# A change to a kernel

A Trainium2 kernel in raw Bass. Each change is traced through the code before it is run; then its result is given, and at the end why.

## The inputs

From the reference program:

~~~python
kernel_name = 'mk_flamingo_gated_d2_seqx_r8_46d71f'
~~~

The reference program's inputs, by name, type and shape:

~~~text
x: float32 [8, 100, 256]
ctx_512: float32 [8, 1444, 64]
g_xattn: float32 [2]
g_ffn: float32 [2]
L0_xattn_Wq: float32 [256, 256]
L0_xattn_Wkv_expand: float32 [512, 64]
L0_xattn_Wout: float32 [256, 256]
L0_ffn_router_w: float32 [8, 256]
L0_ffn_gate_up_proj: float32 [8, 256, 1024]
L0_ffn_down_proj: float32 [8, 512, 256]
L0_ffn_shared_gate_w: float32 [256, 512]
L0_ffn_shared_up_w: float32 [256, 512]
L0_ffn_shared_down_w: float32 [512, 256]
L1_xattn_Wq: float32 [2048, 256]
L1_xattn_w_kc_q: float32 [16, 128, 192]
L1_xattn_w_kc_kv: float32 [16, 128, 64]
L1_xattn_W_qr: float32 [16, 192, 64]
L1_xattn_W_kr: float32 [16, 64, 64]
L1_xattn_Wo: float32 [256, 2048]
L1_ffn_ln1_w: float32 [256]
L1_ffn_ln2_w: float32 [256]
L1_ffn_Wq: float32 [256, 4096]
L1_ffn_Wk: float32 [256, 512]
L1_ffn_Wv: float32 [256, 512]
L1_ffn_Wo: float32 [4096, 256]
L1_ffn_Wr: float32 [256, 32]
L1_ffn_expert_bias: float32 [32]
L1_ffn_Wg: float32 [32, 256, 128]
L1_ffn_Wu: float32 [32, 256, 128]
L1_ffn_Wd: float32 [32, 128, 256]
L1_ffn_Wsg: float32 [256, 128]
L1_ffn_Wsu: float32 [256, 128]
L1_ffn_Wsd: float32 [128, 256]
~~~

## The kernel

This version passes the check below. Parts that the changes do not touch are left out, as marked.

~~~python
import concourse.bass as bass
from concourse import mybir
from contextlib import ExitStack
fp32 = mybir.dt.float32
fp32r = mybir.dt.float32r
bf16 = mybir.dt.bfloat16
u32 = mybir.dt.uint32
ALU = mybir.AluOpType
ACT = mybir.ActivationFunctionType
AX = mybir.AxisListType
def flamingo(nc, a, out, scratch):
    P = 128
    B, S, D = a["x"].shape
    T = B * S
    NC = D // P
    HALF = T // 2
    HB = B // 2
    SK, DC = a["ctx_512"].shape[1:]
    EPS = 1e-5
    MASKED = -1e30
    HPC = 8
    HD0 = P // HPC
    E0 = a["L0_ffn_gate_up_proj"].shape[0]
    I0 = a["L0_ffn_down_proj"].shape[1]
    SL0 = I0 // P
    H1 = a["L1_xattn_w_kc_q"].shape[0]
    QB = a["L1_xattn_w_kc_q"].shape[2]
    QH = QB // 2
    KT = 12
# ... lines 30 to 35 stand in the diff
    HG = NH2 // G2
    E1 = a["L1_ffn_Wg"].shape[0]
    U0 = B * NC
    SCALE0 = float(HD0) ** -0.5
    SCALE1 = float(P) ** -0.5
    ctx = ExitStack()
    with ctx:
        def sb(name, shape, dt=fp32, stack=ctx):
            return stack.enter_context(nc.sbuf_tensor(name, shape, dt))
        def sem(name):
            return ctx.enter_context(nc.semaphore(name))
        xT = sb("xT", [P, NC, T])
        hT = sb("hT", [P, NC, T])
        xc = sb("xc", [P, NC, T])
        sq = sb("sq", [P, NC, T])
        rstd = sb("rstd", [P, T])
        ident = sb("ident", [P, P])
# ... lines 53 to 65 left out
        PS = ctx.enter_context(nc.psum_tensor("PS", [P, 8, 512], fp32))
        st = ExitStack()
# ... lines 68 to 78 left out
        k0T = sb("k0T", [P, NC, T], stack=st)
        v0 = sb("v0", [S, B, D], stack=st)
# ... lines 81 to 87 stand in the diff
        def moe_memory(tag, stack, scaled, weighted):
            m = dict(
                wf=sb(f"{tag}_wf", [P, 4, 6, P], stack=stack),
# ... lines 91 to 106 left out
        st = ExitStack()
# ... lines 108 to 115 left out
        moe0 = moe_memory("e0", st, True, False)
        st.close()
        st = ExitStack()
# ... lines 119 to 125 stand in the diff
        wqr = sb("wqr", [QH, HI, 2, DC], stack=st2)
        wkr = sb("wkr", [DC, HI, DC], stack=st2)
# ... lines 128 to 131 left out
        wqrT = sb("wqrT", [DC, HI, 2, QH], stack=st2)
        wkrT = sb("wkrT", [DC, HI, 2, DC], stack=st2)
# ... lines 134 to 161 stand in the diff
        h1 = sb("h1", [P, NC, T], stack=st)
        R = sb("R", [P, NC, T], stack=st)
        rope2 = sb("rope2", [P, 4, S], stack=st)
        st2 = ExitStack()
        swap = sb("swap", [P, P], stack=st2)
        kr = sb("kr", [P, G2, T], stack=st2)
# ... lines 168 to 171 left out
        st3 = ExitStack()
        wk2 = sb("wk2", [P, NC, G2 * P], stack=st3)
        wv2 = sb("wv2", [P, NC, G2 * P], stack=st3)
        k2 = sb("k2", [P, G2, T], stack=st3)
# ... lines 176 to 178 left out
        st3 = ExitStack()
        qc2 = sb("qc2", [P, B, HG, S], stack=st3)
# ... lines 181 to 187 stand in the diff
        st2.close()
        lg2 = sb("lg2", [S, B, E1], stack=st)
        sc2 = sb("sc2", [S, B, E1], stack=st)
        m82 = sb("m82", [S, B, 8], stack=st)
# ... lines 192 to 197 left out
        moe1 = moe_memory("e1", st, False, True)
        st.close()
        st = ExitStack()
        otok = sb("otok", [S, B, D], stack=st)
        st.close()
        stage = sem("stage")
# ... lines 204 to 209 left out
        p0 = {k: sem(f"l0_{k}") for k in ("q", "qe", "k", "v", "kx", "o", "vz")}
        ATT = ("s", "mx", "sub", "exp", "sum", "rec", "norm", "t", "pte", "pv", "pve")
        at = {k: sem(f"att_{k}") for k in ATT}
# ... lines 213 to 215 left out
        def moe_sems(tag):
            s = {k: sem(f"{tag}_{k}") for k in ("gu", "sg", "act", "ah", "al", "d", "whi", "wlo", "hm", "hh", "hl")}
            s["ld"] = [sem(f"{tag}_ld{i}") for i in range(4)]
            s["sc"] = [sem(f"{tag}_sc{i}") for i in range(2)]
            return s
        ms0, ms1 = moe_sems("m0"), moe_sems("m1")
        ms1["aw"] = sem("m1_aw")
# ... lines 223 to 230 stand in the diff
        block = ctx.enter_context(nc.Block())
        ENG = 5
        def end_stage(eng, turn):
            eng.drain().then_inc(stage, 1)
            eng.wait_ge(stage, turn * ENG)
        ST_TR, ST_N0, ST_PROJ0, ST_ATT0, ST_OUT0, ST_N1, ST_RT0, ST_MOE0, ST_RES0, ST_N2 = range(1, 11)
        NA = H1 // HI
        ST_XA = ST_N2 + 1
        ST_XB = ST_XA + NA
# ... lines 240 to 246 left out
        def toks(b):
            return slice(b * S, (b + 1) * S)
# ... lines 249 to 263 left out
        def _(sp):
# ... lines 265 to 330 left out
            with sp.Fori(0, NA) as it:
# ... lines 332 to 335 left out
                for n in range(2):
                    sp.dma_start(wqr[:, :, n, :], wqr_d[:, hs, n, :]).then_inc(xa["ld"], 16)
                sp.dma_start(wkr[:], wkr_d[:, hs, :]).then_inc(xa["ld"], 16)
                for n in range(2):
                    sp.dma_start(woh[:, :, n, :], wo1[:, hs, n, :]).then_inc(xa["ld"], 16)
# ... lines 341 to 361 stand in the diff
            sp.dma_start(wv2[:], a["L1_ffn_Wv"].rearrange("(c p) n -> p c n", p=P)).then_inc(fs["ldk"], 16)
            sp.dma_start(swap[:], a["swap_halves"]).then_inc(fs["ldk"], 16)
            for n in range(4):
                sp.dma_start(rope2[:, n, :], a["rope_f"][n]).then_inc(fs["tab"], 16)
# ... lines 366 to 399 left out
        def _(pool):
# ... lines 401 to 421 left out
            def normalise(m, n0, u):
# ... lines 423 to 429 stand in the diff
                if u >= 4:
                    pool.wait_ge(at["pv"], u - 3)
                pool.tensor_tensor(kx[:, u % 4], k0T[:, c, None, toks(b)].to_broadcast([P, HPC, S]),
                                   hmask[:, :, None].to_broadcast([P, HPC, S]), ALU.mult).then_inc(p0["kx"], 1)
# ... lines 434 to 471 left out
            with pool.Fori(0, NA) as it:
                for u in range(2 * HI):
# ... lines 474 to 476 left out
                    pool.tensor_tensor(rr[:, u % 2, 0], rp[:, u % 2, 0], rp[:, u % 2, 1], ALU.subtract).then_inc(xa["rr"], 1)
                    pool.tensor_tensor(rr[:, u % 2, 1], rp[:, u % 2, 2], rp[:, u % 2, 3], ALU.add).then_inc(xa["rr"], 1)
                end_stage(pool, it + ST_XA)
# ... lines 480 to 500 stand in the diff
            with pool.Fori(0, G2) as it:
                pool.tensor_copy(vg[:], v2[:, :, bass.ds(it * P, P)]).then_inc(fs["vg"], 1)
# ... lines 503 to 517 left out
        def _(act):
# ... lines 519 to 525 left out
            def norm(t, src):
# ... lines 527 to 543 left out
            for b in range(0, B, 2):
                act.wait_ge(p0["v"], b // 2 + 1)
                act.activation(v0[:, b:b + 2, :], PS[0:S, b // 2, :].rearrange("p (b n) -> p b n", b=2),
                               ACT.Copy)
# ... lines 548 to 572 stand in the diff
            end_stage(act, ST_N1)
# ... lines 574 to 589 left out
            def high_act(m, ms, n, k, first, ready="aw"):
                act.wait_ge(ms[ready], n + 1)
                if not first:
                    act.wait_ge(ms["d"], n - 3)
                act.activation(m["ah"][:, k % 4], m["act"][:, k % 4], ACT.Copy).then_inc(ms["ah"], 1)
            def slices(m, ms, va, count, first, each, turn0, begin=0):
                for j in range(begin, count):
                    v = va + j
                    high_weights(m, ms, v, j % 4, turn0 + j // 4 + 1, first and j < 4, each)
                    for q in range(2):
# ... lines 600 to 606 stand in the diff
                    act.wait_ge(ms0["gu"], (ex - 1) * (2 * SL0))
                act.activation(moe0["hh"][:, slot], moe0["hs"][:], ACT.Copy).then_inc(ms0["hh"], 1)
# ... lines 609 to 615 left out
            moe0_turn(0, True)
# ... lines 617 to 622 stand in the diff
            end_stage(act, ST_N2)
            with act.Fori(0, NA) as it:
# ... lines 625 to 631 left out
                for s in range(2 * HI + 3):
# ... lines 633 to 638 left out
                    if u >= 0:
                        act.wait_ge(xa["qp"], it * (2 * HI) + u + 1)
                        dst = qs[:, (u % 2) * HB:(u % 2) * HB + HB, bass.ds(it * HI + u // 2, 1), :]
                        act.activation(dst[0:DC].rearrange("p b o s -> p (b o) s"),
                                       PS[0:DC, 6 + u % 2, 0:HALF].rearrange("p (b s) -> p b s", s=S), ACT.Copy).then_inc(xa["qhi"], 1)
                        if u >= 2:
                            act.wait_ge(xa["qst"], it * (2 * HI) + u - 1)
# ... lines 646 to 702 stand in the diff
            norm("r0", hT)
# ... lines 704 to 708 left out
            for n in range(2 * G2):
                act.wait_ge(fs["sw"], n + 1)
                act.activation(ksw[:, n // 2, half(n % 2)], PS[:, n, 0:HALF], ACT.Copy).then_inc(fs["swe"], 1)
            for b in range(B):
                act.wait_ge(fs["v"], b + 1)
# ... lines 714 to 732 stand in the diff
            act.wait_ge(ro2["lg"], 1)
            act.activation(sc2[:], PS[0:S, 0, 0:B * E1].rearrange("p (b e) -> p b e", e=E1), ACT.Sigmoid).then_inc(ro2["sig"], 1)
            act.activation(moe1["hh"][:, 0], h1[:], ACT.Copy).then_inc(ms1["hh"], 1)
# ... lines 736 to 740 left out
            with act.Fori(1, E1 // 4) as it:
                slices(moe1, ms1, it * 4, 4, False, 64, it)
# ... lines 743 to 748 stand in the diff
            end_stage(act, ST_FIN)
# ... lines 750 to 754 left out
        def _(dve):
# ... lines 756 to 760 left out
            def norm(t, src, dst, w=None):
# ... lines 762 to 786 left out
            def shift(m, n0, u):
                banks = PS[0:S, 2 * (u % 2):2 * (u % 2) + 2, 0:4 * S].rearrange("p k (h s) -> p k h s", h=4)
# ... lines 789 to 810 stand in the diff
                for c in range(NC):
# ... lines 812 to 849 left out
            def low_act(m, ms, n, k):
                dve.wait_ge(ms["ah"], n + 1)
                dve.tensor_tensor(m["al"][:, k % 4], m["act"][:, k % 4], m["ah"][:, k % 4].bitcast(fp32),
                                  ALU.subtract).then_inc(ms["al"], 1)
            def slices(m, ms, va, count, first, weighted, begin=0):
                for j in range(begin, count):
                    for q in range(2):
# ... lines 857 to 863 stand in the diff
                    dve.wait_ge(ms0["hl"], ex)
                dve.tensor_tensor(moe0["hs"][:], hT[:], moe0["sc"][:, slot:slot + 1, :].to_broadcast([P, NC, T]),
                                  ALU.mult).then_inc(ms0["hm"], 1)
# ... lines 867 to 878 left out
            with dve.Fori(1, E0 // 2 - 1) as it:
# ... lines 880 to 885 stand in the diff
            norm("n2", xT, hT)
            end_stage(dve, ST_N2)
            cosl, sinl, cosh, sinh = (ropeq[:, n, None, :].to_broadcast([QH, HB, S]) for n in range(4))
            with dve.Fori(0, NA) as it:
# ... lines 890 to 898 left out
                for u in range(2 * HI + 2):
                    if u < 2 * HI:
# ... lines 901 to 904 left out
                        lo = PS[0:QH, bl, 0:HALF].rearrange("p (b s) -> p b s", s=S)
                        hi = PS[0:QH, bl + 1, 0:HALF].rearrange("p (b s) -> p b s", s=S)
# ... lines 907 to 912 left out
                    if w >= 0:
                        dve.wait_ge(xa["qlo"], it * (2 * HI) + w + 1)
                        dst = qs[:, (w % 2) * HB:(w % 2) * HB + HB, bass.ds(it * HI + w // 2, 1), :]
                        dve.tensor_tensor(dst[DC:P].rearrange("p b o s -> p (b o) s"),
                                          PS[DC:P, 6 + w % 2, 0:HALF].rearrange("p (b s) -> p b s", s=S),
                                          qlo[DC:P, w % 2].bitcast(fp32).rearrange("p (b s) -> p b s", s=S),
# ... lines 919 to 966 stand in the diff
                    dve.scalar_tensor_tensor(dst, PS[:, c, 0:S], gates[:, 1:2], dst, ALU.mult, ALU.add)
                end_stage(dve, it + ST_XB)
# ... lines 969 to 1025 left out
            dve.tensor_tensor(moe1["hl"][:, 0], h1[:], moe1["hh"][:, 0].bitcast(fp32), ALU.subtract).then_inc(ms1["hl"], 1)
            end_stage(dve, ST_RT1)
            slices(moe1, ms1, 0, 4, True, True)
# ... lines 1029 to 1034 stand in the diff
                    n = 2 * c + h
                    dve.tensor_tensor(R[:, c, half(h)], R[:, c, half(h)], PS[:, 4 + n, 0:HALF], ALU.add).then_inc(fin, 1)
# ... lines 1037 to 1042 left out
        def _(pe):
            mm = pe.matmul
# ... lines 1045 to 1056 left out
            def norm(t, src):
# ... lines 1058 to 1086 left out
            def transpose_unit(m, n0, u):
                pe.wait_ge(at["norm"], n0 + u + 1)
                if u >= 1:
                    pe.wait_ge(at["pte"], n0 + u)
                for h in range(HPC):
                    last = pe.transpose(PS[0:S, 4 + h // 4, (h % 4) * S:(h % 4 + 1) * S], m["P"][:, u % 2, h, :], ident[0:S, 0:S])
                last.then_inc(at["t"], 1)
            def scores0(u):
# ... lines 1095 to 1098 left out
                for k in range(2):
                    bank = PS[0:S, 2 * (u % 2) + k, 0:4 * S]
# ... lines 1101 to 1104 left out
            def values0(u):
                pe.wait_ge(at["pte"], u + 1)
                if u >= 2:
                    pe.wait_ge(at["pve"], u - 1)
                for h in range(HPC):
# ... lines 1110 to 1122 stand in the diff
                    for i in range(NC):
                        last = mm(PS[:, c * 2 + h, 0:HALF], wo0T[:, i, c * P:(c + 1) * P], o0T[:, i, half(h)],
# ... lines 1125 to 1190 left out
            with pe.Fori(0, NA) as it:
# ... lines 1192 to 1214 left out
                for s in range(2 * HI + 2):
# ... lines 1216 to 1232 left out
                    if u >= 0:
# ... lines 1234 to 1237 left out
                        for c in range(2):
                            last = mm(PS[:, 6 + u % 2, 0:HALF], wp[:, u // 2, c, :], rr[:, u % 2, c], start=(c == 0), stop=(c == 1))
# ... lines 1240 to 1247 stand in the diff
                                            kr2[0:n, 4 * g + t].rearrange("p a d -> p (a d)"), ident[0:n, 0:n])
                    last.then_inc(xb["kt"], 1)
                pe.wait_ge(xb["pad"], it * 2 + 2)
# ... lines 1251 to 1297 stand in the diff
                        last = mm(PS[:, c, 0:S], w2x[:, h, c * P:(c + 1) * P], cx[:, h, :], start=(h == 0), stop=(h == H1 - 1))
                    last.then_inc(xb["pr"], 1)
# ... lines 1300 to 1319 left out
            with pe.Fori(0, G2) as it:
# ... lines 1321 to 1342 left out
                def values2(u):
                    pe.wait_ge(at["pte"], it * B + U0 + u + 1)
                    if u >= 1:
                        pe.wait_ge(at["pve"], it * B + U0 + u)
                    for k in range(2):
# ... lines 1348 to 1360 stand in the diff
                    for q in range(2):
                        for h in range(HG):
# ... lines 1363 to 1383 left out
def kernel(**inputs):
# ... lines 1385 to 1391 left out
    B, S, D = inputs["x"].shape
    SK, DC = inputs["ctx_512"].shape[1:]
# ... lines 1394 to 1414 left out
~~~

## The check

Each version is built for the chip and then run in the instruction-level simulator with its race detector on. The run must end, and the outputs must be finite and agree with the reference within bounds. A version can fail by a data race, a semaphore race, a deadlock, NaN or inf, wrong values, a read of memory that it has not written, or a refusal by the build. The simulator fills memory that was never written with NaN and refuses most reads of bytes that still belong to an earlier tile.

## Change 1, to the kernel above

~~~diff
--- before.py
+++ after.py
@@ -30,6 +30,7 @@
     KP = -(-SK // KT)
     KL = SK - (KT - 1) * KP
     SKP = SK + 2
+    HH = DC // 2
     KB = SKP // 3
     NH2 = a["L1_ffn_Wq"].shape[1] // P
     G2 = a["L1_ffn_Wk"].shape[1] // P
@@ -81,7 +82,7 @@
         kx = sb("kx", [P, 4, HPC, S], stack=st)
         vx = sb("vx", [S, 4, HPC * (P + HD0)], stack=st)
         o0T = sb("o0T", [P, NC, T], stack=st)
-        att0 = dict(D=sb("d0", [S, 2, HPC, S], stack=st), P=sb("p0", [S, 2, HPC, S], stack=st),
+        att0 = dict(D=sb("d0", [S, 3, HPC, S], stack=st), P=sb("p0", [S, 2, HPC, S], stack=st),
                     T=sb("pt0", [S, 2, HPC, S], stack=st), mx=sb("mx0", [S, 2, HPC], stack=st),
                     sm=sb("sm0", [S, 2, HPC], stack=st))
         st.close()
@@ -119,7 +120,6 @@
         HI = 4
         w2x = sb("w2x", [P, H1, D], stack=st)
         qs = sb("qs", [P, B, H1, S], fp32r, stack=st)
-        qlo = sb("qlo", [P, 2, HALF], fp32r, stack=st)
         st2 = ExitStack()
         wqh = sb("wqh", [P, HI, D], stack=st2)
         kcq = sb("kcq", [P, HI, QB], stack=st2)
@@ -134,28 +134,31 @@
         wp = sb("wp", [QH, HI, 2, P], stack=st2)
         ropeq = sb("ropeq", [QH, 4, S], stack=st2)
         qhk = sb("qhk", [P, 2, HALF], stack=st2)
+        qlo = sb("qlo", [P, 2, HALF], fp32r, stack=st2)
         rp = sb("rp", [QH, 2, 4, HALF], stack=st2)
         rr = sb("rr", [QH, 2, 2, HALF], stack=st2)
         st2.close()
         st3 = ExitStack()
-        kin = sb("kin", [KP, KT, DC], stack=st3)
-        kcos = sb("kcos", [KP, KT, DC], stack=st3)
-        ksin = sb("ksin", [KP, KT, DC], stack=st3)
-        kt1 = sb("kt1", [KP, KT, DC], stack=st3)
-        kt2 = sb("kt2", [KP, KT, DC], stack=st3)
-        kr2 = sb("kr2", [KP, KT, 2, DC], stack=st3)
+        def key_view(flat, n):
+            return flat[0:KP, n * KT * DC:(n + 1) * KT * DC].rearrange("p (t d) -> p t d", d=DC)
+        kin = key_view(rstd[:], 0)
+        kcos, ksin = (key_view(hT[:].rearrange("p c t -> p (c t)"), n) for n in range(2))
+        cx = xc[:].rearrange("p c t -> p (c t)").rearrange("p (h s) -> p h s", s=S)
+        kr2 = xc[:].rearrange("p c t -> p (c t)")[0:KP, 0:KT * 2 * DC].rearrange("p (t n d) -> p t n d", n=2, d=DC)
         kv2 = sb("kv2", [KP, KT, 2, DC], fp32r, stack=st3)
         kth = sb("kth", [P, SKP], fp32r, stack=st3)
         ktl = sb("ktl", [P, SKP], fp32r, stack=st3)
         qb = sb("qb", [P, H1, S], fp32r, stack=st3)
-        pr = sb("pr", [S, 2, SK], stack=st3)
-        nmx = sb("nmx", [S, 2], stack=st3)
-        sums = sb("sums", [S, 2, 2], stack=st3)
-        rsum = sb("rsum", [S, 2, 2], stack=st3)
-        pf = sb("pf", [KP, 2, 4, S], stack=st3)
-        pth = sb("pth", [KP, KT, 4, S], fp32r, stack=st3)
-        ptl = sb("ptl", [KP, KT, 4, S], fp32r, stack=st3)
-        cx = sb("cx", [P, H1, S], stack=st3)
+        pr_all = sb("pr", [P, 2, SK], stack=st3)
+        pr = [sq[:].rearrange("p c t -> p (c t)")[0:S, 0:SK]] + [pr_all[0:S, n] for n in range(2)]
+        kt1, kt2 = (key_view(pr_all[:].rearrange("p n k -> p (n k)"), n) for n in range(2))
+        mx3 = sb("mx3", [S, 3, 3], stack=st3)
+        nmx = sb("nmx", [S, 3], stack=st3)
+        sums = sb("sums", [S, 3, 3], stack=st3)
+        tsum = sb("tsum", [S, 3], stack=st3)
+        rsum = sb("rsum", [S, 3], stack=st3)
+        pth = sb("pth", [KP, 2, KT, 4, S], fp32r, stack=st3)
+        ptl = sb("ptl", [KP, 2, KT, 4, S], fp32r, stack=st3)
         st3.close()
         st.close()
         st = ExitStack()
@@ -181,7 +184,7 @@
         qs2 = sb("qs2", [P, B, HG, S], stack=st3)
         vg = sb("vg", [S, B, P], stack=st3)
         o2 = sb("o2", [P, HG, B, S], stack=st3)
-        att2 = dict(D=sb("d2", [S, 2, HG, S], stack=st3), P=sb("p2", [S, 2, HG, S], stack=st3),
+        att2 = dict(D=sb("d2", [S, 3, HG, S], stack=st3), P=sb("p2", [S, 2, HG, S], stack=st3),
                     T=sb("pt2", [S, 2, HG, S], stack=st3), mx=sb("mx2", [S, 2, HG], stack=st3),
                     sm=sb("sm2", [S, 2, HG], stack=st3))
         st3.close()
@@ -223,8 +226,8 @@
         ms0["aw"] = ms0["act"]
         xa = {k: sem(f"xa_{k}") for k in ("ld", "rope", "t", "te", "td", "f", "fe", "fd", "qh", "qhe", "qb", "rp", "rr", "qp",
                                           "qlo", "qhi", "qst")}
-        xb = {k: sem(f"xb_{k}") for k in ("ld", "tab", "z", "k1", "k2", "kr", "kvh", "kvl", "kt", "kth", "ktl", "pad",
-                                          "qb", "s", "mx", "ex", "sum", "rec", "nrm", "t", "pf", "ph", "pl", "pv", "cx", "pr")}
+        xb = {k: sem(f"xb_{k}") for k in ("ld", "tab", "z", "k1", "kr", "kvh", "kvl", "kt", "kth", "ktl", "pad",
+                                          "qb", "s", "m3", "mx", "ex", "sum", "rec", "nrm", "t", "ph", "pl", "pv", "cx", "pr")}
         fs = {k: sem(f"f_{k}") for k in ("ldk", "tab", "k", "sw", "swe", "v", "m",
                                          "ldq", "ldo", "vg", "q", "qc", "o")}
         fin, fo_t, fo_e, stored = sem("fin"), sem("fo_t"), sem("fo_e"), sem("stored")
@@ -341,21 +344,24 @@
                     sp.dma_start(kckv[:, :, n, :], kv_d[:, hs, :]).then_inc(xa["ld"], 16)
                 sp.drain().then_inc(stage, 1)
             sp.wait_ge(stage, (ST_XA + NA - 1) * ENG)
-            def key_tiles(t, d):
-                sp.dma_start(d[:, 0:KT - 1, :], t[0:KP * (KT - 1), :].rearrange("(t p) d -> p t d", p=KP))
             sp.wait_ge(xb["z"], 3)
             for tab, src in ((kcos, a["rope_kcos"]), (ksin, a["rope_ksin"])):
                 sp.dma_start(tab[:, 0:KT - 1, :], src[0:KP * (KT - 1), :].rearrange("(t p) d -> p t d", p=KP)).then_inc(xb["tab"], 16)
                 sp.dma_start(tab[0:KL, KT - 1, :], src[KP * (KT - 1):SK, :]).then_inc(xb["tab"], 16)
-            with sp.Fori(0, B) as it:
-                sp.wait_ge(stage, (it + ST_XB - 1) * ENG)
-                cb = a["ctx_512"][bass.ds(it, 1), :, :]
+            def load_keys(b):
+                cb = a["ctx_512"][bass.ds(b, 1), :, :]
                 sp.dma_start(kin[:, 0:KT - 1, :],
                              cb[:, 0:KP * (KT - 1), :].rearrange("o (t p) d -> p (o t) d", p=KP)).then_inc(xb["ld"], 16)
                 sp.dma_start(kin[0:KL, KT - 1, :],
                              cb[:, KP * (KT - 1):SK, :].rearrange("o p d -> p (o d)")).then_inc(xb["ld"], 16)
+            load_keys(0)
+            with sp.Fori(0, B - 1) as it:
+                sp.wait_ge(stage, (it + ST_XB - 1) * ENG)
+                sp.wait_ge(xb["kr"], it * 3 + 3)
+                load_keys(it + 1)
                 sp.drain().then_inc(stage, 1)
-            sp.wait_ge(stage, (ST_XB + B - 1) * ENG)
+            sp.wait_ge(stage, (ST_XB + B - 2) * ENG)
+            end_stage(sp, ST_XB + B - 1)
             for t in range(ST_N3, ST_KV):
                 end_stage(sp, t)
             sp.dma_start(wk2[:], a["L1_ffn_Wk"].rearrange("(c p) n -> p c n", p=P)).then_inc(fs["ldk"], 16)
@@ -423,7 +429,7 @@
                 pool.wait_ge(at["rec"], n0 + u + 1)
                 if u >= 2:
                     pool.wait_ge(at["t"], n0 + u - 1)
-                pool.tensor_tensor(m["P"][:, u % 2], m["D"][:, u % 2],
+                pool.tensor_tensor(m["P"][:, u % 2], m["D"][:, u % 3],
                                    m["sm"][:, u % 2, :, None].to_broadcast([S, HPC, S]), ALU.mult).then_inc(at["norm"], 1)
             def expand(u):
                 b, c = u // NC, u % NC
@@ -480,21 +486,14 @@
             pool.memset(kin[:], 0.0).then_inc(xb["z"], 1)
             pool.memset(kcos[:], 0.0).then_inc(xb["z"], 1)
             pool.memset(ksin[:], 0.0).then_inc(xb["z"], 1)
-            HH = DC // 2
             with pool.Fori(0, B) as it:
                 pool.tensor_copy(qb[:], qs[:, bass.ds(it, 1), :, :].rearrange("p o h s -> p (o h) s")).then_inc(xb["qb"], 1)
-                pool.wait_ge(xb["tab"], 64)
-                pool.wait_ge(xb["ld"], it * 32 + 32)
-                pool.tensor_tensor(kt1[:], kin[:], kcos[:], ALU.mult).then_inc(xb["k1"], 1)
-                pool.tensor_tensor(kt2[:, :, 0:HH], kin[:, :, HH:DC], ksin[:, :, 0:HH], ALU.mult).then_inc(xb["k2"], 1)
-                pool.tensor_tensor(kt2[:, :, HH:DC], kin[:, :, 0:HH], ksin[:, :, HH:DC], ALU.mult).then_inc(xb["k2"], 1)
-                pool.wait_ge(xb["k1"], it + 1)
-                pool.wait_ge(xb["k2"], it * 2 + 2)
-                for n in range(2):
-                    pool.tensor_tensor(kr2[:, :, n, :], kt1[:], kt2[:], ALU.add).then_inc(xb["kr"], 1)
+                pool.wait_ge(xb["kvh"], it + 1)
+                pool.tensor_tensor(kv2[:, :, 1, :], kr2[:, :, 0, :], kv2[:, :, 0, :].bitcast(fp32), ALU.subtract).then_inc(xb["kvl"], 1)
                 for h in range(H1):
                     pool.wait_ge(xb["rec"], it * H1 + h + 1)
-                    pool.tensor_tensor(pr[:, h % 2, :], pr[:, h % 2, :], rsum[:, h % 2, 1:2].to_broadcast([S, SK]), ALU.mult).then_inc(xb["nrm"], 1)
+                    pool.tensor_tensor(pr[h % 3], pr[h % 3], rsum[:, h % 3:h % 3 + 1].to_broadcast([S, SK]),
+                                       ALU.mult).then_inc(xb["nrm"], 1)
                 end_stage(pool, it + ST_XB)
             for t in range(ST_N3, ST_F):
                 end_stage(pool, t)
@@ -548,25 +547,23 @@
             end_stage(act, ST_PROJ0)
             def exps(m, n0, u, scale):
                 act.wait_ge(at["sub"], n0 + u + 1)
-                act.activation(m["D"][:, u % 2], m["D"][:, u % 2], ACT.Exp, scale=scale).then_inc(at["exp"], 1)
+                act.activation(m["D"][:, u % 3], m["D"][:, u % 3], ACT.Exp, scale=scale).then_inc(at["exp"], 1)
             def keep_transposed(m, n0, u):
                 act.wait_ge(at["t"], n0 + u + 1)
                 if u >= 2:
                     act.wait_ge(at["pv"], n0 + u - 1)
                 act.activation(m["T"][:, u % 2].rearrange("p (k h) s -> p k (h s)", k=2), PS[0:S, 4:6, 0:4 * S],
                                ACT.Copy).then_inc(at["pte"], 1)
-            for s in range(U0):
-                exps(att0, 0, s, SCALE0)
-                if s >= 1:
-                    keep_transposed(att0, 0, s - 1)
-                if s >= 2:
-                    u = s - 2
-                    act.wait_ge(at["pv"], u + 1)
-                    act.activation(o0T[:, u % NC, toks(u // NC)], PS[:, 6 + u % 2, 0:S], ACT.Copy).then_inc(at["pve"], 1)
-            keep_transposed(att0, 0, U0 - 1)
-            for u in (U0 - 2, U0 - 1):
+            def keep0(u):
                 act.wait_ge(at["pv"], u + 1)
                 act.activation(o0T[:, u % NC, toks(u // NC)], PS[:, 6 + u % 2, 0:S], ACT.Copy).then_inc(at["pve"], 1)
+            for s in range(U0 + 3):
+                if s < U0:
+                    exps(att0, 0, s, SCALE0)
+                if 2 <= s < U0 + 2:
+                    keep_transposed(att0, 0, s - 2)
+                if s >= 3:
+                    keep0(s - 3)
             end_stage(act, ST_ATT0)
             end_stage(act, ST_OUT0)
             norm("n1", None)
@@ -600,7 +597,8 @@
                         k = 2 * j + q
                         n = 2 * va + k
                         gate(m, ms, n, k, first and k < 2)
-                        high_act(m, ms, n, k, first and k < 4)
+                        if not (first and k == 0):
+                            high_act(m, ms, n - 1, (k - 1) % 8, first and k < 5)
             def scaled_high(ex, slot, first):
                 act.wait_ge(ms0["hm"], ex + 1)
                 if not first:
@@ -617,6 +615,7 @@
             with act.Fori(1, E0 // 2) as it:
                 moe0_turn(it, False)
             slices(moe0, ms0, E0 * SL0, SL0, False, 48, E0)
+            high_act(moe0, ms0, 2 * (E0 + 1) * SL0 - 1, 2 * SL0 - 1, False)
             end_stage(act, ST_MOE0)
             end_stage(act, ST_RES0)
             norm("n2", None)
@@ -646,57 +645,43 @@
                         act.activation(qlo[DC:P, u % 2], PS[DC:P, 6 + u % 2, 0:HALF], ACT.Copy).then_inc(xa["qlo"], 1)
                 end_stage(act, it + ST_XA)
             with act.Fori(0, B) as it:
-                act.wait_ge(xb["kr"], it * 2 + 2)
-                act.activation(kv2[:, :, 0, :], kr2[:, :, 0, :], ACT.Copy).then_inc(xb["kvh"], 1)
                 for g in range(3):
                     act.wait_ge(xb["kt"], it * 3 + g + 1)
                     n = 4 * KP if g < 2 else 3 * KP + KL
                     act.activation(kth[:, g * 4 * KP:g * 4 * KP + n], PS[:, g, 0:n], ACT.Copy).then_inc(xb["kth"], 1)
-                def exp_head(h):
-                    act.wait_ge(xb["mx"], it * H1 + h + 1)
-                    if h >= 2:
-                        act.wait_ge(xb["t"], it * (3 * H1) + 3 * (h - 2) + 3)
-                    bs = 3 * (h % 2)
-                    act.activation(pr[:, h % 2, 0:2 * KB].rearrange("p (g n) -> p g n", g=2), PS[0:S, bs:bs + 2, 0:KB],
-                                   ACT.Exp, bias=nmx[:, h % 2:h % 2 + 1], accum_out=sums[:, h % 2, 0:1]).then_inc(xb["ex"], 1)
-                    act.activation(pr[:, h % 2, 2 * KB:SK], PS[0:S, bs + 2, 0:KB - 2],
-                                   ACT.Exp, bias=nmx[:, h % 2:h % 2 + 1], accum_out=sums[:, h % 2, 1:2]).then_inc(xb["ex"], 1)
-                def keep_group(h, g):
+                act.activation(kv2[:, :, 0, :], kr2[:, :, 0, :], ACT.Copy).then_inc(xb["kvh"], 1)
+                def exp_part(h, g):
                     k = 3 * h + g
-                    n = k % 2
-                    act.wait_ge(xb["t"], it * (3 * H1) + k + 1)
-                    if k >= 2:
-                        act.wait_ge(xb["pl"], it * (3 * H1) + k - 1)
-                        act.wait_ge(xb["ph"], it * (3 * H1) + k - 1)
-                    if g < 2:
-                        act.activation(pf[:, n].rearrange("p t s -> p (t s)"), PS[0:KP, 6, 0:4 * S], ACT.Copy).then_inc(xb["pf"], 1)
-                    else:
-                        act.activation(pf[:, n, 0:3].rearrange("p t s -> p (t s)"), PS[0:KP, 6, 0:3 * S], ACT.Copy)
-                        act.activation(pf[0:KL, n, 3], PS[0:KL, 6, 3 * S:4 * S], ACT.Copy).then_inc(xb["pf"], 1)
+                    if g == 0:
+                        act.wait_ge(xb["mx"], it * H1 + h + 1)
+                        if h >= 3:
+                            act.wait_ge(xb["t"], it * (3 * H1) + 3 * (h - 3) + 3)
+                    n = KB if g < 2 else SK - 2 * KB
+                    act.activation(pr[h % 3][:, g * KB:g * KB + n], PS[0:S, k % 5, 0:n], ACT.Exp, bias=nmx[:, h % 3:h % 3 + 1],
+                                   accum_out=sums[:, h % 3, g:g + 1]).then_inc(xb["ex"], 1)
                 def high_group(h, g):
                     k = 3 * h + g
-                    n = k % 2
-                    act.wait_ge(xb["pf"], it * (3 * H1) + k + 1)
-                    if h % 4 == 0 and h >= 4 and g == 0:
-                        act.wait_ge(xb["pv"], it * (H1 // 4) + h // 4)
+                    bank = PS[:, 5 + k % 2, 0:4 * S]
+                    act.wait_ge(xb["t"], it * (3 * H1) + k + 1)
+                    if h % 4 == 0 and h >= 8 and g == 0:
+                        act.wait_ge(xb["pv"], it * (H1 // 4) + h // 4 - 1)
+                    p = pth[:, (h // 4) % 2, 4 * g:4 * g + 4, h % 4, :]
                     if g < 2:
-                        act.activation(pth[:, 4 * g:4 * g + 4, h % 4, :], pf[:, n], ACT.Copy).then_inc(xb["ph"], 1)
+                        act.activation(p, bank[0:KP].rearrange("p (t s) -> p t s", s=S), ACT.Copy).then_inc(xb["ph"], 1)
                     else:
-                        act.activation(pth[:, 8:11, h % 4, :], pf[:, n, 0:3], ACT.Copy)
-                        act.activation(pth[0:KL, 11, h % 4, :], pf[0:KL, n, 3], ACT.Copy).then_inc(xb["ph"], 1)
-                def keep_context(q):
-                    act.wait_ge(xb["pv"], it * (H1 // 4) + q + 1)
-                    act.activation(cx[:, 4 * q:4 * q + 4, :].rearrange("p h s -> p (h s)"), PS[:, 7, 0:4 * S],
-                                   ACT.Copy).then_inc(xb["cx"], 1)
-                exp_head(0)
-                for h in range(H1):
-                    if h + 1 < H1:
-                        exp_head(h + 1)
+                        act.activation(p[:, 0:3], bank[0:KP, 0:3 * S].rearrange("p (t s) -> p t s", s=S), ACT.Copy)
+                        act.activation(p[0:KL, 3], bank[0:KL, 3 * S:4 * S], ACT.Copy).then_inc(xb["ph"], 1)
+                for h in range(-2, H1 + 5):
+                    if h >= 8 and h % 4 == 0:
+                        q = h // 4 - 2
+                        act.wait_ge(xb["pv"], it * (H1 // 4) + q + 1)
+                        act.activation(cx[:, 4 * q:4 * q + 4, :].rearrange("p h s -> p (h s)"), PS[:, 7, 0:4 * S],
+                                       ACT.Copy).then_inc(xb["cx"], 1)
                     for g in range(3):
-                        keep_group(h, g)
-                        high_group(h, g)
-                    if h % 4 == 3:
-                        keep_context(h // 4)
+                        if 0 <= h < H1:
+                            high_group(h, g)
+                        if h + 2 < H1:
+                            exp_part(h + 2, g)
                 end_stage(act, it + ST_XB)
             norm("n3", None)
             end_stage(act, ST_N3)
@@ -714,19 +699,16 @@
                 act.activation(v2[:, b, :], PS[0:S, b, :], ACT.Copy)
             end_stage(act, ST_KR)
             with act.Fori(0, G2) as it:
-                for s in range(B):
-                    exps(att2, it * B + U0, s, SCALE1)
-                    if s >= 1:
-                        keep_transposed(att2, it * B + U0, s - 1)
-                    if s >= 2:
-                        act.wait_ge(at["pv"], it * B + U0 + s - 1)
-                        act.activation(o2[:, :, s - 2, :].rearrange("p (k h) s -> p k h s", k=2),
+                for s in range(B + 3):
+                    if s < B:
+                        exps(att2, it * B + U0, s, SCALE1)
+                    if 2 <= s < B + 2:
+                        keep_transposed(att2, it * B + U0, s - 2)
+                    if s >= 3:
+                        u = s - 3
+                        act.wait_ge(at["pv"], it * B + U0 + u + 1)
+                        act.activation(o2[:, :, u, :].rearrange("p (k h) s -> p k h s", k=2),
                                        PS[:, 6:8, 0:4 * S].rearrange("p k (h s) -> p k h s", h=4), ACT.Copy).then_inc(at["pve"], 1)
-                keep_transposed(att2, it * B + U0, B - 1)
-                for u in (B - 2, B - 1):
-                    act.wait_ge(at["pv"], it * B + U0 + u + 1)
-                    act.activation(o2[:, :, u, :].rearrange("p (k h) s -> p k h s", k=2),
-                                   PS[:, 6:8, 0:4 * S].rearrange("p k (h s) -> p k h s", h=4), ACT.Copy).then_inc(at["pve"], 1)
                 end_stage(act, it + ST_F)
             norm("r1", R)
             end_stage(act, ST_R1)
@@ -743,6 +725,8 @@
             act.wait_ge(ms1["ld"][0], (E1 // 4) * 64 + 48)
             high_weights(moe1, ms1, E1, 0, E1 // 4, False, 64)
             for k in range(2):
+                if k == 0:
+                    high_act(moe1, ms1, 2 * E1 - 1, 7, False)
                 gate(moe1, ms1, 2 * E1 + k, k, False)
                 high_act(moe1, ms1, 2 * E1 + k, k, False, "act")
             end_stage(act, ST_MOE1)
@@ -789,22 +773,22 @@
                 dve.wait_ge(at["s"], n0 + u + 1)
                 dve.tensor_reduce(m["mx"][:, u % 2].rearrange("p (k h) -> p k h", k=2), banks, AX.X, ALU.max).then_inc(at["mx"], 1)
                 dve.wait_ge(at["mx"], n0 + u + 1)
-                if u >= 2:
-                    dve.wait_ge(at["norm"], n0 + u - 1)
-                dve.tensor_tensor(m["D"][:, u % 2].rearrange("p (k h) s -> p k h s", k=2), banks,
+                if u >= 3:
+                    dve.wait_ge(at["norm"], n0 + u - 2)
+                dve.tensor_tensor(m["D"][:, u % 3].rearrange("p (k h) s -> p k h s", k=2), banks,
                                   m["mx"][:, u % 2].rearrange("p (k h) -> p k h", k=2)[:, :, :, None].to_broadcast([S, 2, 4, S]),
                                   ALU.subtract).then_inc(at["sub"], 1)
             def inverse_sum(m, n0, u):
                 dve.wait_ge(at["exp"], n0 + u + 1)
-                dve.tensor_reduce(m["mx"][:, u % 2], m["D"][:, u % 2], AX.X, ALU.add).then_inc(at["sum"], 1)
+                dve.tensor_reduce(m["mx"][:, u % 2], m["D"][:, u % 3], AX.X, ALU.add).then_inc(at["sum"], 1)
                 dve.wait_ge(at["sum"], n0 + u + 1)
                 dve.reciprocal(m["sm"][:, u % 2], m["mx"][:, u % 2]).then_inc(at["rec"], 1)
             def softmax_units(m, n0, count):
                 for s in range(count + 1):
+                    if s >= 1:
+                        inverse_sum(m, n0, s - 1)
                     if s < count:
                         shift(m, n0, s)
-                    if s >= 1:
-                        inverse_sum(m, n0, s - 1)
             softmax_units(att0, 0, B * NC)
             end_stage(dve, ST_ATT0)
             def residual(done, base, gcol):
@@ -857,7 +841,8 @@
                         k = 2 * j + q
                         n = 2 * va + k
                         product(m, ms, n, k, first and k < 4, j % 4 if weighted else None, q)
-                        low_act(m, ms, n, k)
+                        if not (first and k == 0):
+                            low_act(m, ms, n - 1, (k - 1) % 8)
             def scale_tokens(ex, slot, first, turn):
                 dve.wait_ge(ms0["sc"][slot], turn * 16)
                 if not first:
@@ -880,6 +865,7 @@
                 moe0_turn(it, False)
             moe0_turn(E0 // 2 - 1, False, last=True)
             slices(moe0, ms0, E0 * SL0, SL0, False, False)
+            low_act(moe0, ms0, 2 * (E0 + 1) * SL0 - 1, 2 * SL0 - 1)
             end_stage(dve, ST_MOE0)
             residual(None, 4, 2)
             end_stage(dve, ST_RES0)
@@ -919,48 +905,64 @@
                                           ALU.subtract).then_inc(xa["qst"], 1)
                 end_stage(dve, it + ST_XA)
             with dve.Fori(0, B) as it:
-                dve.wait_ge(xb["kvh"], it + 1)
-                dve.tensor_tensor(kv2[:, :, 1, :], kr2[:, :, 0, :], kv2[:, :, 0, :].bitcast(fp32), ALU.subtract).then_inc(xb["kvl"], 1)
+                dve.wait_ge(xb["ld"], it * 32 + 32)
+                dve.wait_ge(xb["tab"], 64)
+                dve.tensor_tensor(kt1[:], kin[:], kcos[:], ALU.mult).then_inc(xb["k1"], 1)
+                dve.tensor_tensor(kt2[:, :, 0:HH], kin[:, :, HH:DC], ksin[:, :, 0:HH], ALU.mult).then_inc(xb["k1"], 1)
+                dve.tensor_tensor(kt2[:, :, HH:DC], kin[:, :, 0:HH], ksin[:, :, HH:DC], ALU.mult).then_inc(xb["k1"], 1)
+                dve.wait_ge(xb["k1"], it * 3 + 3)
+                for g in range(3):
+                    tl = slice(4 * g, 4 * g + 4)
+                    dve.tensor_tensor(kr2[:, tl], kt1[:, tl, None, :].to_broadcast([KP, 4, 2, DC]),
+                                      kt2[:, tl, None, :].to_broadcast([KP, 4, 2, DC]), ALU.add).then_inc(xb["kr"], 1)
                 for g in range(3):
                     dve.wait_ge(xb["kth"], it * 3 + g + 1)
                     n = 4 * KP if g < 2 else 3 * KP + KL
                     cols = slice(g * 4 * KP, g * 4 * KP + n)
                     dve.tensor_tensor(ktl[:, cols], PS[:, g, 0:n], kth[:, cols].bitcast(fp32), ALU.subtract).then_inc(xb["ktl"], 1)
-                dve.wait_ge(xb["ktl"], it * 3 + 1)
-                dve.tensor_copy(kth[:, SK:SKP], kth[:, 0:2]).then_inc(xb["pad"], 1)
-                dve.tensor_copy(ktl[:, SK:SKP], ktl[:, 0:2]).then_inc(xb["pad"], 1)
+                    if g == 0:
+                        dve.wait_ge(xb["ktl"], it * 3 + 1)
+                        dve.tensor_copy(kth[:, SK:SKP], kth[:, 0:2]).then_inc(xb["pad"], 1)
+                        dve.tensor_copy(ktl[:, SK:SKP], ktl[:, 0:2]).then_inc(xb["pad"], 1)
+                def inverse(h):
+                    dve.wait_ge(xb["ex"], it * (3 * H1) + 3 * h + 3)
+                    if h >= 3:
+                        dve.wait_ge(xb["nrm"], it * H1 + h - 2)
+                    dve.tensor_reduce(tsum[:, h % 3:h % 3 + 1], sums[:, h % 3], AX.X, ALU.add).then_inc(xb["sum"], 1)
+                    dve.wait_ge(xb["sum"], it * H1 + h + 1)
+                    dve.reciprocal(rsum[:, h % 3:h % 3 + 1], tsum[:, h % 3:h % 3 + 1]).then_inc(xb["rec"], 1)
+                def maximum_part(h, g):
+                    k = 3 * h + g
+                    dve.wait_ge(xb["s"], it * (3 * H1) + k + 1)
+                    dve.tensor_reduce(mx3[:, h % 3, g:g + 1], PS[0:S, k % 5, 0:KB], AX.X, ALU.max).then_inc(xb["m3"], 1)
                 def maximum(h):
-                    bs = 3 * (h % 2)
-                    dve.wait_ge(xb["s"], it * H1 + h + 1)
-                    if h >= 2:
-                        dve.wait_ge(xb["ex"], it * (2 * H1) + 2 * h - 2)
-                    dve.tensor_reduce(nmx[:, h % 2:h % 2 + 1], PS[0:S, bs:bs + 3, 0:KB], AX.XY, ALU.max, negate=True).then_inc(xb["mx"], 1)
-                def inverse(h):
-                    dve.wait_ge(xb["ex"], it * (2 * H1) + 2 * h + 2)
-                    if h >= 2:
-                        dve.wait_ge(xb["nrm"], it * H1 + h - 1)
-                    dve.tensor_tensor(rsum[:, h % 2, 0:1], sums[:, h % 2, 0:1], sums[:, h % 2, 1:2], ALU.add).then_inc(xb["sum"], 1)
-                    dve.wait_ge(xb["sum"], it * H1 + h + 1)
-                    dve.reciprocal(rsum[:, h % 2, 1:2], rsum[:, h % 2, 0:1]).then_inc(xb["rec"], 1)
+                    dve.wait_ge(xb["m3"], it * (3 * H1) + 3 * h + 3)
+                    if h >= 3:
+                        dve.wait_ge(xb["ex"], it * (3 * H1) + 3 * (h - 3) + 3)
+                    dve.tensor_reduce(nmx[:, h % 3:h % 3 + 1], mx3[:, h % 3], AX.X, ALU.max, negate=True).then_inc(xb["mx"], 1)
                 def low_group(h, g):
                     k = 3 * h + g
-                    n = k % 2
+                    bank = PS[:, 5 + k % 2, 0:4 * S]
+                    lo, hi = (t[:, (h // 4) % 2, 4 * g:4 * g + 4, h % 4, :] for t in (ptl, pth))
                     dve.wait_ge(xb["ph"], it * (3 * H1) + k + 1)
                     if g < 2:
-                        dve.tensor_tensor(ptl[:, 4 * g:4 * g + 4, h % 4, :], pf[:, n], pth[:, 4 * g:4 * g + 4, h % 4, :].bitcast(fp32),
+                        dve.tensor_tensor(lo, bank[0:KP].rearrange("p (t s) -> p t s", s=S), hi.bitcast(fp32),
                                           ALU.subtract).then_inc(xb["pl"], 1)
                     else:
-                        dve.tensor_tensor(ptl[:, 8:11, h % 4, :], pf[:, n, 0:3], pth[:, 8:11, h % 4, :].bitcast(fp32), ALU.subtract)
-                        dve.tensor_tensor(ptl[0:KL, 11, h % 4, :], pf[0:KL, n, 3], pth[0:KL, 11, h % 4, :].bitcast(fp32),
+                        dve.tensor_tensor(lo[:, 0:3], bank[0:KP, 0:3 * S].rearrange("p (t s) -> p t s", s=S),
+                                          hi[:, 0:3].bitcast(fp32), ALU.subtract)
+                        dve.tensor_tensor(lo[0:KL, 3], bank[0:KL, 3 * S:4 * S], hi[0:KL, 3].bitcast(fp32),
                                           ALU.subtract).then_inc(xb["pl"], 1)
-                maximum(0)
-                inverse(0)
-                for h in range(H1):
-                    if h + 1 < H1:
-                        maximum(h + 1)
+                for h in range(-3, H1):
+                    if 0 <= h + 1 < H1:
                         inverse(h + 1)
                     for g in range(3):
-                        low_group(h, g)
+                        if h + 3 < H1:
+                            maximum_part(h + 3, g)
+                        if h >= 0:
+                            low_group(h, g)
+                    if h + 3 < H1:
+                        maximum(h + 3)
                 for c in range(NC):
                     dve.wait_ge(xb["pr"], it * NC + c + 1)
                     dst = xT[:, c, bass.ds(it * S, S)]
@@ -1029,6 +1031,7 @@
             with dve.Fori(1, E1 // 4) as it:
                 slices(moe1, ms1, it * 4, 4, False, True)
             slices(moe1, ms1, E1, 1, False, False)
+            low_act(moe1, ms1, 2 * E1 + 1, 1)
             end_stage(dve, ST_MOE1)
             for c in range(NC):
                 for h in range(2):
@@ -1110,13 +1113,13 @@
                     last = mm(PS[:, 6 + u % 2, 0:S], vx[:, u % 4, h * P:(h + 1) * P], att0["T"][:, u % 2, h, :],
                               start=(h == 0), stop=(h == HPC - 1))
                 last.then_inc(at["pv"], 1)
-            for s in range(U0 + 2):
+            for s in range(U0 + 3):
                 if s < U0:
                     scores0(s)
-                if s >= 2:
-                    values0(s - 2)
-                if 1 <= s <= U0:
-                    transpose_unit(att0, 0, s - 1)
+                if s >= 3:
+                    values0(s - 3)
+                if 2 <= s < U0 + 2:
+                    transpose_unit(att0, 0, s - 2)
             end_stage(pe, ST_ATT0)
             for c in range(NC):
                 for h in range(2):
@@ -1240,8 +1243,8 @@
                         last.then_inc(xa["qp"], 1)
                 end_stage(pe, it + ST_XA)
             with pe.Fori(0, B) as it:
-                pe.wait_ge(xb["kr"], it * 2 + 2)
                 for g in range(3):
+                    pe.wait_ge(xb["kr"], it * 3 + g + 1)
                     for t in range(4):
                         n = KP if 4 * g + t < KT - 1 else KL
                         last = pe.transpose(PS[:, g, t * KP:t * KP + n],
@@ -1251,47 +1254,46 @@
                 pe.wait_ge(xb["ktl"], it * 3 + 3)
                 pe.wait_ge(xb["qb"], it + 1)
                 def score_part(h, g):
-                    if h >= 2 and g == 0:
-                        pe.wait_ge(xb["ex"], it * (2 * H1) + 2 * h - 2)
-                    bank = PS[0:S, 3 * (h % 2) + g, 0:KB]
+                    k = 3 * h + g
+                    if k >= 5:
+                        pe.wait_ge(xb["ex"], it * (3 * H1) + k - 4)
+                    bank = PS[0:S, k % 5, 0:KB]
                     mm(bank, qb[:, h, :], kth[:, g * KB:(g + 1) * KB], start=True, stop=False)
-                    last = mm(bank, qb[:, h, :], ktl[:, g * KB:(g + 1) * KB], start=False, stop=True)
-                    if g == 2:
-                        last.then_inc(xb["s"], 1)
+                    mm(bank, qb[:, h, :], ktl[:, g * KB:(g + 1) * KB], start=False, stop=True).then_inc(xb["s"], 1)
                 def turn_part(h, g):
                     k = 3 * h + g
                     if g == 0:
                         pe.wait_ge(xb["nrm"], it * H1 + h + 1)
-                    if k >= 1:
-                        pe.wait_ge(xb["pf"], it * (3 * H1) + k)
+                    if k >= 2:
+                        pe.wait_ge(xb["pl"], it * (3 * H1) + k - 1)
                     for t in range(4):
                         tile_ = 4 * g + t
                         n = KP if tile_ < KT - 1 else KL
-                        last = pe.transpose(PS[0:n, 6, t * S:(t + 1) * S], pr[:, h % 2, tile_ * KP:tile_ * KP + n], ident[0:S, 0:S])
+                        last = pe.transpose(PS[0:n, 5 + k % 2, t * S:(t + 1) * S], pr[h % 3][:, tile_ * KP:tile_ * KP + n],
+                                            ident[0:S, 0:S])
                     last.then_inc(xb["t"], 1)
-                def values(q):
-                    pe.wait_ge(xb["pl"], it * (3 * H1) + 12 * (q + 1))
-                    pe.wait_ge(xb["kvl"], it + 1)
-                    if q >= 1:
-                        pe.wait_ge(xb["cx"], it * (H1 // 4) + q)
-                    for t in range(KT):
+                def values(q, part):
+                    if part == 0:
+                        pe.wait_ge(xb["pl"], it * (3 * H1) + 12 * (q + 1))
+                        pe.wait_ge(xb["kvl"], it + 1)
+                        if q >= 1:
+                            pe.wait_ge(xb["cx"], it * (H1 // 4) + q)
+                    for t in range(3 * part, 3 * part + 3):
                         n = KP if t < KT - 1 else KL
                         for m, p_ in enumerate((pth, ptl)):
                             last = mm(PS[:, 7, 0:4 * S], kv2[0:n, t].rearrange("p a d -> p (a d)"),
-                                      p_[0:n, t].rearrange("p h s -> p (h s)"),
+                                      p_[0:n, q % 2, t].rearrange("p h s -> p (h s)"),
                                       start=(t == 0 and m == 0), stop=(t == KT - 1 and m == 1))
-                    last.then_inc(xb["pv"], 1)
-                for g in range(3):
-                    score_part(0, g)
-                for g in range(3):
-                    score_part(1, g)
-                for h in range(H1):
+                    if part == 3:
+                        last.then_inc(xb["pv"], 1)
+                for h in range(-3, H1 + 4):
                     for g in range(3):
-                        turn_part(h, g)
-                        if h + 2 < H1:
-                            score_part(h + 2, g)
-                    if h % 4 == 3:
-                        values(h // 4)
+                        if 0 <= h < H1:
+                            turn_part(h, g)
+                        if h + 3 < H1:
+                            score_part(h + 3, g)
+                    if h >= 4:
+                        values(h // 4 - 1, h % 4)
                 pe.wait_ge(xb["cx"], it * (H1 // 4) + H1 // 4)
                 for c in range(NC):
                     for h in range(H1):
@@ -1348,13 +1350,13 @@
                         last = mm(PS[:, 6 + k, 0:4 * S], vg[:, u, :], att2["T"][:, u % 2, 4 * k:4 * k + 4, :].rearrange("p h s -> p (h s)"),
                                   start=True, stop=True)
                     last.then_inc(at["pv"], 1)
-                for s in range(B + 2):
+                for s in range(B + 3):
                     if s < B:
                         scores2(s)
-                    if s >= 2:
-                        values2(s - 2)
-                    if 1 <= s <= B:
-                        transpose_unit(att2, it * B + U0, s - 1)
+                    if s >= 3:
+                        values2(s - 3)
+                    if 2 <= s < B + 2:
+                        transpose_unit(att2, it * B + U0, s - 2)
                 pe.wait_ge(at["pve"], it * B + U0 + B)
                 pe.wait_ge(fs["ldo"], it * 16 + 16)
                 for c in range(NC):
~~~

### Trace

1. Hunks in order.
   - HH becomes a setup constant.
   - att0 and att2 `D` grow from 2 to 3 slots; `P`, `T`, `mx`, `sm` stay at 2.
   - `qlo` moves into st2. In st3, `kin`, `kcos`/`ksin`, `cx`/`kr2` and `pr[0]` become views of `rstd`, `hT`, `xc` and `sq`; `kt1`/`kt2` view `pr_all`. `pf` goes, `pth`/`ptl` double, and `mx3`, `tsum` appear.
   - Semaphores `k2`, `pf` go and `m3` comes.
   - SP prefetches keys one batch ahead.
   - Pool: `normalise` reads D by `u % 3`; key rotation leaves Pool, `kvl` arrives.
   - Act: `exps` on 3 slots, `keep_transposed` one step later, `high_act` one unit later; the XB stage uses score banks 0-4 and transpose banks 5-6.
   - DVE: the D wait changes to `norm >= n0+u-2`, `inverse_sum` runs before `shift`, `low_act` is one unit later, and XB is rewritten.
   - PE: transposes lag 2 steps, values lag 3; XB is rewritten.

2. Key buffers. Does SP overwrite `kin` too early? `sp.wait_ge(xb["kr"], it * 3 + 3)` precedes `load_keys(it + 1)`, and DVE issues `kr` only after `xb["k1"] >= it*3+3`, so all three reads of `kin` are over. Two DMAs of 16 per batch give 32, matching `it*32+32`. SP stage counts: B-1 in the loop plus one `end_stage` make B. Closed.

3. `cx` and `kr2` share `xc`. Act first writes `cx` after `pv`. PE gives `pv` after waiting for `kvl`, and Pool's `kvl` follows `kvh`. Every reader of `kr2` is therefore finished. The next write to `kr2` follows `end_stage`. `kt1`/`kt2` against `pr[1]`, `pr[2]`: Act waits for three `kt`, each after a `kr`. Closed.

4. XB slots of 3. At h=3, `nmx[0]` is rewritten after `ex >= 3`, that is exp of head 0. `sums[0]` and `pr[0]` are rewritten by Act after `t >= 3`, which follows `nrm` and `rec` of head 0. `rsum[0]` is rewritten after `dve.wait_ge(xb["nrm"], it * H1 + h - 2)` = 1, so Pool has read it. Each of these slots is rewritten behind a wait.

5. XB banks. `score_part` k=5 writes bank 0 after `ex >= 1`. k=8 waits for `ex >= 4`, exp(1,0), which needs mx(1) from scores 3-5, already issued. Turn k=2 writes bank 5 after `pl >= 1`; DVE reaches `low_group(0,0)` after `maximum_part(3,0)`, whose score k=9 precedes that turn on PE. Does values(1,0) at h=8 hang on `cx >= 1`? Act stores context 0 at its h=8 after `pv >= 1`, given by values(0,3) at PE h=7. The last context comes at Act h=H1+4, inside `range(-2, H1 + 5)`. No cycle.

6. Delayed `high_act`/`low_act`. For moe1, k=0 handles unit n-1 with (−1)%8=7, slot 3, the slot of the previous turn's k=7. The tails 2*E1-1, 2*E1 and 2*E1+1 use slots 3, 0 and 1. PE must issue gate-up n+1 before down n; that order is in lines left out.

7. Attention `D` on 3 slots. `shift(u)` overwrites D[u%3], last read by norm(u-3). `dve.wait_ge(at["norm"], n0 + u - 2)` means norms 0..u-3 are done. Closed for D.

8. `mx` still has 2 slots. `shift(u)` writes mx[u%2]; its last reader is the reciprocal in inverse_sum(u-2), earlier on DVE's own strict FIFO queue and two steps back, with `sum` and `mx` waits between. The Pool engine never reads it.

9. `sm` still has 2 slots. Does anything hold reciprocal(u) until Pool's norm(u-2) has read `sm[:, u % 2]`? Before the change, `shift(u)` waited for `norm >= n0+u-1`, so norm(u-2) was done before inverse_sum(u). That wait protected both D and `sm`. Now for u=2: DVE runs shift(0), inverse_sum(0), shift(1), inverse_sum(1), shift(2), inverse_sum(2). shift(2) has no norm wait at all (`if u >= 3`). inverse_sum(2) waits for `exp >= n0+3` and its own `sum`, then writes sm[0]. norm(0) on Pool reads sm[0] and waits only for `rec >= n0+1`.

10. Could `exp` carry the order indirectly? Before exps(2), Act has run exps(0) and exps(1) only; `keep_transposed(0)` comes at s=2, after exps(2). Before scores(2), PE has run scores 0 and 1; `transpose_unit(0)` also comes at s=2, after the scores. So, Pool's other work apart, neither chain contains norm(0).
    - Middle trip u=5: shift(5) waits for norm count 3, norms 0-2. Act before exps(5) has done keep_transposed(2), and PE before score 5 has transposed unit 2. Both reach norm(2), while sm[1] is still wanted by norm(3).
    - Last trip u=B-1 has the same gap: ordered through norm(u-3), needed through norm(u-2).

11. Could Pool's other work close it? In att0, PE's scores use `kx`, built by Pool in `expand`; the interleaving of expand with normalise is left out, so it may order some units there. In att2 `softmax_units` and the lag loops have the same form, and the printed Pool work in that loop is one `vg` copy per turn. The waits inside `scores2` are left out, but scores produce no need for a norm two units back. The gap stays open there, at least.

12. A different queue gives no order by itself: the Trainium skill's architecture page says engines run in parallel and synchronize only through semaphores. DVE write and Pool read of the same `sm` bytes are therefore unordered.

13. Weighing. XB aliasing and its schedule hold on the printed lines; moe order and the SBUF total depend on unseen values. The concrete fault is the weakened norm wait with `sm` left at two slots, present on every schedule as a missing order and met in the first attention stage unless Pool's hidden interleave covers it, otherwise in att2. The race detector is expected to report reciprocal(u) against norm(u-2).

Verdict before the run: it fails with a data race (chance of passing: 9 in 100).

### Result

The version failed with a data race.

~~~text
RaceCondition: Single-core race (core 0)
WRITE(sm2) without proper synchronization with prior op READ(sm2) which is Pool instruction #324, but this WRITE is only synchronized with Pool instructions through #323.
Prior Instruction I-1063 :  PL TensorTensor wait:S[att_rec]>=R[Pool_tmp_1060] out=[dt.float32@p2_set:[[1600, 100], [1, 800]]] in=[dt.float32@d2_set:[[2400, 100], [1, 800]], dt.float32@sm2_set:[[16, 100], [1, 8], [0, 100]]] op=AluOpType.mult  update:S[att_norm]++1
Current Instruction I-4229 : DVE Reciprocal wait:S[att_sum]>=R[DVE_tmp_4220] out=[dt.float32@sm2_set:[[16, 100], [1, 8]]] in=[dt.float32@mx2_set:[[16, 100], [1, 8]]]  update:S[att_rec]++1
~~~

## Trying a fix

Step 9 found it: DVE I-4229 rewrites `sm2` while synchronized only through Pool #323, and #324 is I-1063, the `normalise` read. With `sm` at two slots, a repair needs `norm(u-2)` before `reciprocal(u)`. A wait there serves both stages, leaves `D` at three slots and takes no space.

~~~diff
--- before.py
+++ after.py
@@ -783,4 +783,6 @@
                 dve.tensor_reduce(m["mx"][:, u % 2], m["D"][:, u % 3], AX.X, ALU.add).then_inc(at["sum"], 1)
                 dve.wait_ge(at["sum"], n0 + u + 1)
+                if u >= 2:
+                    dve.wait_ge(at["norm"], n0 + u - 1)
                 dve.reciprocal(m["sm"][:, u % 2], m["mx"][:, u % 2]).then_inc(at["rec"], 1)
             def softmax_units(m, n0, count):
~~~

Norm count `n0 + u - 1` covers units through u-2, the last reader of the reused `sm` slot. `shift(u+1)`, next on DVE, already waits for the same count, so a deadlock is unlikely; the last unit's wait needs only earlier norms. No memory is added. The remaining risk is a fault that this race hid in later stages, such as the delayed `high_act` and `low_act` with their left-out PE order. Chance of passing: 85 in 100.

The patched version passed the check.

The pass confirms that the added wait removes the reported race and brings no deadlock in this check; the patched version was not run on a chip. It cures the fault. It gives up the freedom of reciprocal(u) to run before norm(u-2), and `D` keeps its third slot. Restoring `n0 + u - 1` in `shift` is another place to mend, but takes back the relaxed wait. For `sm0` the need was not tested alone.

## Why change 1 failed

The deciding rule, from the Trainium skill's architecture page, is that engines run in parallel and only semaphores order them. Before the change, the stricter norm wait in `shift` protected `sm` along with `D`. On a chip a late Pool multiply could use unit u's inverse sum for unit u-2: real harm if the timing falls so (not run).

The trace in hindsight. The forecast of the trace was right, by the right cause. Step 9 decided it, with steps 10 and 11 excluding indirect order in att2.

Step 8 is false in "two steps back": `inverse_sum(u-2)` runs at s=u-1, one step before `shift(u)`; its conclusion stands.

Step 11 left att0 open because the Pool interleave of `expand` and `normalise` is left out, and step 13 carried that. The report names `sm2`, so att0 was likely ordered by that hidden code. Step 6 rested on left-out PE order and step 13 left the SBUF total open; the patched version, unchanged in both, passed and settles these for the check.

To carry over. When a buffer gains a slot and its reuse wait is relaxed, list every other buffer that the old wait protected, and recount its slots against the last reader that the new wait, or any other order in the code, proves finished.
